# A change to a kernel

A Trainium2 kernel in raw Bass. Each change is traced through the code before it is run; then its result is given, and at the end why.

## The inputs

The reference program's inputs, by name, type and shape:

~~~text
x: float32 [16, 512, 256]
adj: int32 [16, 512, 512]
L0_gnn_attn_w: float32 [3, 512]
L0_gnn_attn_b: float32 [3]
L0_gnn_W1: float32 [3, 256, 1024]
L0_gnn_b1: float32 [3, 1024]
L0_gnn_W2: float32 [3, 1024, 256]
L0_gnn_b2: float32 [3, 256]
L0_gnn_g1: float32 [3, 256]
L0_gnn_beta1: float32 [3, 256]
L0_gnn_g2: float32 [3, 256]
L0_gnn_beta2: float32 [3, 256]
L1_gnn_W: float32 [256, 256]
L1_gnn_a: float32 [512, 1]
~~~

## The kernel

This version passes the check below. Parts that the changes do not touch are left out, as marked.

~~~python
from contextlib import ExitStack
import concourse.bass as bass
from concourse import mybir
F32 = mybir.dt.float32
F32R = mybir.dt.float32r
BF16 = mybir.dt.bfloat16
I32 = mybir.dt.int32
ALU = mybir.AluOpType
ACT = mybir.ActivationFunctionType
P = 128
EPS = 1e-5
SLOPE = 0.2
MASKED = -1e30
class Counted:
    def __init__(self, sem, per, unit):
        self.sem, self.per, self.unit = sem, per, unit
    def at(self, step, k=None):
        return step * (self.per * self.unit) + (self.per if k is None else k) * self.unit
def begun(value):
    return not isinstance(value, int) or value > 0
def gnn_program(nc, x, adj, attn_w, attn_b, W1, b1, W2, b2, g1, beta1, g2, beta2, Wl, al, out):
    B, N, D = x.shape
    LAYERS, _, F = W1.shape
    NC = N // P
    KC = D // P
    FC = F // P
    STEPS = 2 * LAYERS
    PAIRS = B // 2
    RING = 3
    LAST = LAYERS - 1
    BY_VECTOR = (1, 3, 4)
    BY_POOL = tuple(f for f in range(FC) if f not in BY_VECTOR)
    POOL_MASKED = NC - 1
    def lo_turn(f):
        return (1, BY_VECTOR.index(f) + 1) if f in BY_VECTOR else (0, BY_POOL.index(f) + 1)
    with ExitStack() as ctx:
        def sb(name, shape, dt):
            return ctx.enter_context(nc.sbuf_tensor(name, shape, dt))
        def sem(name, per=1, unit=1):
            return Counted(ctx.enter_context(nc.semaphore(name)), per, unit)
# ... lines 41 to 45 left out
        VECS = LAYERS * (FC + 2 * KC)
# ... lines 47 to 61 left out
        x_nat = sb("x_nat", [P, 2, NC, D + 1], F32)
# ... lines 63 to 71 left out
        mask_g = sb("mask_g", [P, NC, N], BF16)
        probs = sb("probs", [P, NC, N], F32)
        g_full = sb("g_full", [P, 2, N], F32)
        gelu_hi = sb("gelu_hi", [P, RING, N], F32R)
        gelu_lo = sb("gelu_lo", [P, RING, N], F32R)
        normed = sb("normed", [P, NC, D], F32)
        wh = sb("wh", [P, NC, D], F32)
        h_last = sb("h_last", [P, KC, N], F32)
        stats = sb("stats", [P, NC, 6], F32)
        mean_sum = sb("mean_sum", [P, NC], F32)
        mean_gap = sb("mean_gap", [P, NC], F32)
        squares = sb("squares", [P, NC], F32)
        gap_sq = sb("gap_sq", [P, NC], F32)
        mean = sb("mean", [P, NC], F32)
        var_eps = sb("var_eps", [P, NC], F32)
        rstd = sb("rstd", [P, NC], F32)
        s_i = sb("s_i", [P, NC], F32)
        s_j = sb("s_j", [P, NC], F32)
        s_j8 = sb("s_j8", [P, NC], F32)
        s_j2 = sb("s_j2", [P, NC], F32)
        s_max = sb("s_max", [P, NC], F32)
        sg_i = sb("sg_i", [P, NC], F32)
        sg_j = sb("sg_j", [P, NC], F32)
        sg_j8 = sb("sg_j8", [P, NC], F32)
        sg_low = sb("sg_low", [P, NC], F32)
        o_tmp = sb("o_tmp", [P, 2, D], F32)
        low_sb = sb("low_sb", [P, N], F32)
        top = sb("top", [P, NC], F32)
        high = sb("high", [P, NC], F32)
        low = sb("low", [P, NC], F32)
        r_sum = sb("r_sum", [P, NC], F32)
        col_max = sb("col_max", [P, NC], F32)
        col_neg = sb("col_neg", [P, NC], F32)
        col_sum = sb("col_sum", [P, NC], F32)
        col_r = sb("col_r", [P, NC], F32)
        h_full = probs[:, 0:KC, :]
        junk = h_last[:, :, :].rearrange("p k n -> p (k n)").bitcast(BF16)
        vec_rows = o_tmp[0:VECS, 0, 0:P]
        a_row = normed[:, 0:2, :]
        b2_two = wh[0:2, 0:LAYERS, :]
        ones_f = wh[0:2, LAYERS, 0:P]
        b2_round = h_last[0:2, :, :].rearrange("p k n -> p (k n)")[:, 0:LAYERS * D].bitcast(F32R).rearrange(
            "p (l d) -> p l d", l=LAYERS)
        def bank(name):
            return ctx.enter_context(nc.psum_tensor(name, [P, 512], F32))
        ps_u = [bank("ps_u0"), bank("ps_u1")]
        ps_d = [bank("ps_d0"), bank("ps_d1")]
        ps_a = [bank("ps_a0"), bank("ps_a1")]
# ... lines 120 to 125 left out
        vec_ready = sem("vec_ready")
        setup_v = sem("setup_v")
        x_loaded = [sem(f"x_loaded{side}", 1, 16) for side in range(2)]
        adj_loaded = [sem(f"adj_loaded{i}", NC // 2, 16) for i in range(2)]
        ln0_chain = sem("ln0_chain", 4)
        ln0_rstd = sem("ln0_rstd")
        ln0_apply = sem("ln0_apply")
        x0_ready = sem("x0_ready")
        self_added = sem("self_added", NC)
        nat_ready = sem("nat_ready", NC)
        mask_pe = sem("mask_pe", NC + 1)
        mask_ready = sem("mask_ready", NC + 1)
        s_ready = sem("s_ready")
# ... lines 139 to 146 left out
        agg_done = sem("agg_done", NC)
# ... lines 148 to 155 left out
        h_ready = sem("h_ready", KC)
# ... lines 157 to 169 left out
        lng_rstd = sem("lng_rstd")
        lng_apply = sem("lng_apply")
        g_tr = sem("g_tr", KC)
        g_act = sem("g_act", KC)
        wh_done = sem("wh_done", NC)
        wh_copy = sem("wh_copy", NC)
        sg_copy = sem("sg_copy", NC)
        sg_rows = sem("sg_rows")
        mask_g_ready = sem("mask_g_ready", 2)
        g_rows = sem("g_rows")
        g_low = sem("g_low")
        g_q = sem("g_q", NC)
        g_max = sem("g_max", NC)
        g_neg = sem("g_neg", NC)
# ... lines 184 to 197 left out
        SETUP = 4 + 4 * (LAYERS - 1) + 2 * KC
        SMALL = 10
        def staged(i):
            _, _, _, k, n = weight_loads[i]
            return stage[i % 2][:, 0:k * n].rearrange("p (k n) -> p k n", k=k)
        def each_pair(engine, body):
            body(0, True, PAIRS == 1)
            if PAIRS > 2:
                with engine.Fori(1, PAIRS - 1) as pair:
                    body(pair, False, False)
            if PAIRS > 1:
                body(PAIRS - 1, False, True)
# ... lines 210 to 244 left out
            def load_residual(pair, side):
                g = pair * 2 + side
                if begun(stored[side].at(pair - 1)):
                    sp.wait_ge(stored[side].sem, stored[side].at(pair - 1))
                sp.dma_start(x_res[:, side, :, :], x[g].rearrange("(c p) d -> p c d", p=P)).then_inc(res_loaded[side].sem, 16)
            def store(g, side):
                for c in range(NC):
                    sp.wait_ge(o_ready.sem, o_ready.at(g, c + 1))
                    sp.dma_start(out[g][c * P:(c + 1) * P, :], x_res[:, side, c, :]).then_inc(stored[side].sem, 16)
# ... lines 254 to 276 left out
        def _(pe):
            def columns_to_rows(dst, col):
                for c in range(NC):
                    last = pe.transpose(dst[:, c * P:(c + 1) * P], col[:, c:c + 1].broadcast_to([P, P]),
                                        ident[:, :])
                return last
# ... lines 283 to 293 left out
            def scores_row(n):
                pe.wait_ge(s_ready.sem, s_ready.at(n))
                columns_to_rows(ps_t[0], s_j).then_inc(sj_bc.sem, 1)
            def bound_rows(n):
                pe.wait_ge(row_chain.sem, row_chain.at(n))
                columns_to_rows(ps_t[0], low).then_inc(rows_bc.sem, 1)
                columns_to_rows(ps_t[1], high).then_inc(rows_bc.sem, 1)
            def attend_out(n, side, layer, g, late):
                if layer == 0:
                    pe.wait_ge(x0_ready.sem, x0_ready.at(g))
                else:
                    pe.wait_ge(x_ready.sem, x_ready.at(n - 2))
                for c in range(NC):
                    if c >= 2:
                        pe.wait_ge(y_ready.sem, y_ready.at(n, c - 1))
                    elif late is not None:
                        pe.wait_ge(o_leaky.sem, o_leaky.at(late, NC - 1 + c))
                    elif begun(y_ready.at(n - 1)):
                        pe.wait_ge(y_ready.sem, y_ready.at(n - 1))
                    for j in range(NC):
                        if c == 0:
                            pe.wait_ge(p_ready.sem, p_ready.at(n, j + 1))
                        last = pe.matmul(ps_a[c % 2][:, 0:D + 1], probs[:, j, c * P:(c + 1) * P], x_nat[:, side, j, :],
                                         start=(j == 0), stop=(j == NC - 1))
                    last.then_inc(agg_done.sem, 1)
            def turn_tokens(applied, turned, step):
                pe.wait_ge(applied.sem, applied.at(step))
                for k in range(KC):
                    for c in range(NC):
                        last = pe.transpose(ps_t[k][:, c * P:(c + 1) * P], normed[:, c, k * P:(k + 1) * P], ident[:, :])
                    last.then_inc(turned.sem, 1)
# ... lines 325 to 340 left out
            def up(n, layer, f):
                pe.wait_ge(gelu_done.sem, gelu_done.at(n, f - 1))
                lhs = slice(f * P, (f + 1) * P)
                terms = [(w, h, k) for k in range(KC) for w, h in ((w1_hi, h_hi), (w1_hi, h_lo), (w1_lo, h_hi))]
                for i, (w, h, k) in enumerate(terms):
                    last = pe.matmul(ps_u[f % 2][:, :], w[:, layer, k, lhs], h[:, k, :],
                                     start=(i == 0), stop=(i == len(terms) - 1))
                last.then_inc(u_done.sem, 1)
# ... lines 349 to 361 left out
            def down(n, layer, f):
                if f == 0:
                    residual(n, layer)
                by, turn = lo_turn(f)
                pe.wait_ge(lo_done[by].sem, lo_done[by].at(n, turn))
                r = f % RING
                for c in range(NC):
                    cols = (c % 2) * D
                    tok = slice(c * P, (c + 1) * P)
                    for i, (h, w) in enumerate(((gelu_hi, w2_hi), (gelu_hi, w2_lo), (gelu_lo, w2_hi))):
                        last = pe.matmul(ps_d[c // 2][:, cols:cols + D], h[:, r, tok], w[:, layer, f, :],
                                         start=False, stop=(f == FC - 1 and i == 2), skip_group_check=True)
                    if f == FC - 1 and c % 2 == 1:
                        last.then_inc(d_done.sem, 1)
                    if f < FC - 1 and c == NC - 1:
                        last.then_inc(d_used.sem, 1)
            def project(g, n):
                pe.wait_ge(g_act.sem, g_act.at(g))
                for c in range(NC):
                    if c >= 2:
                        pe.wait_ge(sg_copy.sem, sg_copy.at(g, c - 1))
                    else:
                        pe.wait_ge(y_ready.sem, y_ready.at(n, NC - 1 + c))
                    for k in range(KC):
                        last = pe.matmul(ps_a[c % 2][:, 0:D + 2], h_last[:, k, c * P:(c + 1) * P], w_last[:, k, :],
                                         start=(k == 0), stop=(k == KC - 1))
                    last.then_inc(wh_done.sem, 1)
            def final_rows(g):
                pe.wait_ge(sg_rows.sem, sg_rows.at(g))
                columns_to_rows(ps_a[1], sg_i)
                columns_to_rows(ps_a[0], sg_low).then_inc(g_rows.sem, 1)
            def final_out(g, chunks):
                pe.wait_ge(wh_scaled.sem, wh_scaled.at(g))
                for c in chunks:
                    if c >= 2:
                        pe.wait_ge(o_leaky.sem, o_leaky.at(g, c - 1))
                    for j in range(NC):
                        last = pe.matmul(ps_a[c % 2][:, 0:D], probs[:, j, c * P:(c + 1) * P], wh[:, j, :],
                                         start=(j == 0), stop=(j == NC - 1))
                    last.then_inc(o_done.sem, 1)
            pe.wait_ge(consts.sem, consts.at(2))
            pe.wait_ge(loaded.sem, loaded.at(SMALL - 1))
            pe.transpose(ps_t[0][:, 0:VECS], vec_rows, ident[0:VECS, 0:VECS]).then_inc(vec_tr.sem, 1)
            pe.wait_ge(vec_ready.sem, vec_ready.at(0))
# ... lines 406 to 414 left out
            pe.wait_ge(setup_v.sem, setup_v.at(SETUP - 1))
            def regular_slot(n, side, layer, late, prepare, graph_a, layer_a):
                up_first(n, layer)
                up(n, layer, 2)
# ... lines 419 to 453 left out
            def final_slot(n, side, layer, final, late, attend, graph_a, layer_a):
# ... lines 455 to 464 left out
                if late is not None:
                    mask_transposes(graph_a, 1, (4,))
                    final_out(late, range(NC))
                    pe.wait_ge(mask_ready.sem, mask_ready.at(graph_a, NC + 1))
                    scores_row(n + 1)
                up(n, layer, 4)
# ... lines 471 to 479 left out
                    pe.wait_ge(q_ready.sem, q_ready.at(n + 1))
                turn_tokens(lng_apply, g_tr, final)
                down(n, layer, 4)
                if attend:
                    attend_out(n + 1, 1 - side, layer_a, graph_a, late)
                project(final, n + 1 if attend else n)
                up(n, layer, 7)
                down(n, layer, 5)
                final_rows(final)
                down(n, layer, 6)
                if attend:
                    turn_tokens(ln1_apply, h_tr, n + 1)
                down(n, layer, 7)
            def pair_body(pair, first, last):
                for n, side, layer, final, prepare, attend, layer_a in slots(pair, first, last):
# ... lines 495 to 508 left out
        def _(act):
            def mask_copies(g, side, chunks):
                if begun(mask_g_ready.at(g - 2)):
                    act.wait_ge(mask_g_ready.sem, mask_g_ready.at(g - 2))
                for c in chunks:
                    act.wait_ge(mask_pe.sem, mask_pe.at(g, c + 1))
                    src = ps_t[c % 2][:, :].bitcast(BF16)[:, 0:N].rearrange("p (j i) -> p j i", i=P)
                    dst = mask_t[:, side, :, c * P:(c + 1) * P] if c < NC else diag_t[:, side, :, :]
                    act.activation(dst, src, ACT.Copy).then_inc(mask_ready.sem, 1)
            def low_row(n):
                act.wait_ge(rows_bc.sem, rows_bc.at(n, 1))
                act.activation(low_sb[:, :], ps_t[0][:, :], ACT.Copy).then_inc(low_ready.sem, 1)
            def exps(n):
                for j in range(NC):
                    if j < POOL_MASKED:
                        act.wait_ge(q_masked[0].sem, q_masked[0].at(n, j + 1))
                    else:
                        act.wait_ge(q_masked[1].sem, q_masked[1].at(n, j - POOL_MASKED + 1))
                    act.activation(probs[:, j, :], probs[:, j, :], ACT.Exp, bias=s_j2[:, j:j + 1]).then_inc(p_ready.sem, 1)
            def h_split(n, layer):
                for k in range(KC):
                    act.wait_ge(h_tr.sem, h_tr.at(n, k + 1))
                    act.activation(h_hi[:, k, :], ps_t[k][:, :], ACT.Identity,
                                   bias=beta1_col[:, layer, k:k + 1], scale=g1_col[:, layer, k:k + 1]).then_inc(hi_ready.sem, 1)
                    act.activation(h_full[:, k, :], ps_t[k][:, :], ACT.Identity, bias=beta1_col[:, layer, k:k + 1],
                                   scale=g1_col[:, layer, k:k + 1]).then_inc(h_act.sem, 1)
            def gelu(n, layer, f):
                act.wait_ge(u_done.sem, u_done.at(n, f + 1))
                by, turn = lo_turn((f - 2) % FC)
                step = n if f >= 2 else n - 1
                if begun(lo_done[by].at(step, turn)):
                    act.wait_ge(lo_done[by].sem, lo_done[by].at(step, turn))
                act.activation(g_full[:, f % 2, :], ps_u[f % 2][:, :], ACT.Gelu, bias=b1_col[:, layer, f:f + 1])
                if f >= RING:
                    act.wait_ge(d_used.sem, d_used.at(n, f - RING + 1))
                act.activation(gelu_hi[:, f % RING, :], ps_u[f % 2][:, :], ACT.Gelu,
                               bias=b1_col[:, layer, f:f + 1]).then_inc(gelu_done.sem, 1)
            def final_h(g):
                for k in range(KC):
                    act.wait_ge(g_tr.sem, g_tr.at(g, k + 1))
                    act.activation(h_last[:, k, :], ps_t[k][:, :], ACT.Relu).then_inc(g_act.sem, 1)
            def final_wh(g):
                for c in range(NC):
                    act.wait_ge(wh_done.sem, wh_done.at(g, c + 1))
                    act.activation(wh[:, c, :], ps_a[c % 2][:, 0:D], ACT.Copy).then_inc(wh_copy.sem, 1)
            def final_low(g):
                act.wait_ge(g_rows.sem, g_rows.at(g))
                act.activation(low_sb[:, :], ps_a[0][:, :], ACT.Copy).then_inc(g_low.sem, 1)
            def final_exps(g):
                for j in range(NC):
                    act.wait_ge(g_neg.sem, g_neg.at(g, j + 1))
                    act.activation(probs[:, j, :], probs[:, j, :], ACT.Exp, bias=col_neg[:, j:j + 1],
                                   accum_out=col_sum[:, j:j + 1]).then_inc(g_exp.sem, 1)
            act.wait_ge(vec_tr.sem, vec_tr.at(0))
            act.activation(vec_col[:, :], ps_t[0][:, 0:VECS], ACT.Copy).then_inc(vec_ready.sem, 1)
            act.wait_ge(vec_ready.sem, vec_ready.at(0))
            mask_copies(0, 0, range(NC + 1))
            low_row(0)
            exps(0)
            h_split(0, 0)
            mask_copies(1, 1, range(NC + 1))
            def pair_body(pair, first, last):
                for n, side, layer, final, prepare, attend, layer_a in slots(pair, first, last):
                    late = pair * 2 - 2 + side if layer == 0 and not first else None
# ... lines 573 to 577 left out
                        mask_copies(masks_y, 1, (0, 1))
                    if late is not None:
                        final_exps(late)
                    gelu(n, layer, 2)
                    if masks_y is not None:
                        mask_copies(masks_y, 1, (2, 3))
                    gelu(n, layer, 3)
                    if masks_y is not None:
                        mask_copies(masks_y, 1, (4,))
                    gelu(n, layer, 4)
                    if attend:
                        low_row(n + 1)
                        exps(n + 1)
                    if final is not None:
                        final_h(final)
                    gelu(n, layer, 5)
                    gelu(n, layer, 6)
                    if final is not None:
                        final_wh(final)
                    if masks_x is not None:
                        mask_copies(masks_x, 0, (0, 1))
                    gelu(n, layer, 7)
                    if masks_x is not None:
                        mask_copies(masks_x, 0, (2, 3, 4))
                    if final is not None:
                        final_low(final)
                    if attend:
                        h_split(n + 1, layer_a)
            each_pair(act, pair_body)
            final_exps(B - 2)
            final_h(B - 1)
            final_wh(B - 1)
# ... lines 610 to 612 left out
        def _(dve):
            def norm_stats(source, chain, idx):
                for c in range(NC):
                    last = dve.bn_stats(stats[:, c, :], source(c))
                last.then_inc(chain.sem, 1)
                variance(chain, idx)
            def variance(chain, idx):
# ... lines 620 to 626 left out
                dve.scalar_tensor_tensor(out=gap_sq[:, :], in0=mean_gap[:, :], scalar=0.25,
                                         in1=mean_gap[:, :], op0=ALU.mult, op1=ALU.mult).then_inc(chain.sem, 1)
                dve.wait_ge(chain.sem, chain.at(idx, 3))
                dve.scalar_tensor_tensor(out=var_eps[:, :], in0=squares[:, :], scalar=1.0 / D,
# ... lines 631 to 638 left out
            def prepare_masks(g, side):
                for c in range(NC):
                    blk = slice(c * P, (c + 1) * P)
                    dve.wait_ge(adj_loaded[c % 2].sem, adj_loaded[c % 2].at(g, c // 2 + 1))
                    dve.tensor_scalar(mask_nat[:, side, c, :], adj_in[:, c % 2, :], 0.0, MASKED, ALU.is_le, ALU.mult)
                    dve.tensor_scalar(diag_nat[:, c, :], adj_in[:, c % 2, blk], 0.0, MASKED, ALU.is_le, ALU.mult)
                    dve.tensor_tensor(adj_self[:, :], adj_in[:, c % 2, blk], ident[:, :], ALU.add).then_inc(self_added.sem, 1)
                    dve.wait_ge(self_added.sem, self_added.at(g, c + 1))
                    dve.tensor_scalar(mask_nat[:, side, c, blk], adj_self[:, :], 0.0, MASKED,
                                      ALU.is_le, ALU.mult).then_inc(nat_ready.sem, 1)
                    dve.wait_ge(nat_ready.sem, nat_ready.at(g, c + 1))
            def prepare_x(g, side, pair, meanwhile=None):
                dve.wait_ge(x_loaded[side].sem, x_loaded[side].at(pair))
                norm_stats(lambda c: x_nat[:, side, c, 0:D], ln0_chain, g)
                if meanwhile is not None:
                    gelu_rest(meanwhile, 1)
                dve.wait_ge(ln0_rstd.sem, ln0_rstd.at(g))
                for c in range(NC):
                    last = dve.tensor_scalar(x_nat[:, side, c, 0:D], x_nat[:, side, c, 0:D], mean[:, c:c + 1],
                                             rstd[:, c:c + 1], ALU.subtract, ALU.mult)
                last.then_inc(ln0_apply.sem, 1)
                dve.wait_ge(ln0_apply.sem, ln0_apply.at(g))
                dve.tensor_scalar(x_nat[:, side, :, 0:D], x_nat[:, side, :, 0:D], 0.0, None, ALU.max).then_inc(x0_ready.sem, 1)
                dve.wait_ge(x0_ready.sem, x0_ready.at(g))
            def token_dots(source, row_i, row_j, init_i, init_j, to_i, to_j):
                for c in range(NC):
                    dve.tensor_tensor_reduce(junk[:, 2 * c * D:(2 * c + 1) * D], source(c), row_i, 1.0, init_i,
                                             ALU.mult, ALU.add, to_i[:, c:c + 1])
                    last = dve.tensor_tensor_reduce(junk[:, (2 * c + 1) * D:(2 * c + 2) * D], source(c), row_j, 1.0,
                                                    init_j, ALU.mult, ALU.add, to_j[:, c:c + 1])
                return last
            def neighbour_max(n, side):
                dve.wait_ge(sj_bc.sem, sj_bc.at(n))
                dve.tensor_scalar(s_j8[:, :], s_j[:, :], 1.0 - SLOPE, None, ALU.mult)
                dve.tensor_scalar(s_j2[:, :], s_j[:, :], SLOPE, None, ALU.mult)
                for c in range(NC):
                    last = dve.tensor_tensor_reduce(junk[:, c * N:(c + 1) * N], ps_t[0][:, :], mask_nat[:, side, c, :],
                                                    1.0, -3e38, ALU.add, ALU.max, s_max[:, c:c + 1])
                last.then_inc(max_ready.sem, 1)
                dve.wait_ge(max_ready.sem, max_ready.at(n))
                dve.tensor_tensor(high[:, :], s_i[:, :], s_max[:, :], ALU.add).then_inc(row_chain.sem, 1)
                dve.wait_ge(row_chain.sem, row_chain.at(n, 1))
                dve.scalar_tensor_tensor(out=top[:, :], in0=high[:, :], scalar=SLOPE, in1=high[:, :],
                                         op0=ALU.mult, op1=ALU.max).then_inc(row_chain.sem, 1)
                dve.wait_ge(row_chain.sem, row_chain.at(n, 2))
                dve.tensor_tensor(high[:, :], s_i[:, :], top[:, :], ALU.subtract)
                dve.scalar_tensor_tensor(out=low[:, :], in0=s_i[:, :], scalar=SLOPE, in1=top[:, :],
                                         op0=ALU.mult, op1=ALU.subtract).then_inc(row_chain.sem, 1)
            def bounded_scores(n, side, graph_before=None):
                dve.wait_ge(low_ready.sem, low_ready.at(n))
                dve.wait_ge(rows_bc.sem, rows_bc.at(n))
                if begun(agg_done.at(n - 1)):
                    dve.wait_ge(agg_done.sem, agg_done.at(n - 1))
                if begun(h_ready.at(n - 1)):
                    dve.wait_ge(h_ready.sem, h_ready.at(n - 1))
                if graph_before is not None:
                    dve.wait_ge(o_done.sem, o_done.at(graph_before))
                for j in range(NC):
                    dve.scalar_tensor_tensor(out=probs[:, j, :], in0=ps_t[1][:, :], scalar=s_j8[:, j:j + 1],
                                             in1=low_sb[:, :], op0=ALU.add, op1=ALU.max).then_inc(q_ready.sem, 1)
                for j in range(POOL_MASKED, NC):
                    dve.wait_ge(q_ready.sem, q_ready.at(n, j + 1))
                    dve.tensor_tensor(probs[:, j, :], probs[:, j, :], mask_t[:, side, j, :],
                                      ALU.add).then_inc(q_masked[1].sem, 1)
            def attention_sum(n, side):
                for c in range(NC):
                    dve.wait_ge(agg_done.sem, agg_done.at(n, c + 1))
                    dve.reciprocal(r_sum[:, c:c + 1], ps_a[c % 2][:, D:D + 1]).then_inc(rsum_ready.sem, 1)
                    dve.wait_ge(rsum_ready.sem, rsum_ready.at(n, c + 1))
                    dve.scalar_tensor_tensor(out=normed[:, c, :], in0=ps_a[c % 2][:, 0:D],
                                             scalar=r_sum[:, c:c + 1], in1=x_nat[:, side, c, 0:D],
                                             op0=ALU.mult, op1=ALU.add).then_inc(y_ready.sem, 1)
                    dve.wait_ge(y_ready.sem, y_ready.at(n, c + 1))
                    last = dve.bn_stats(stats[:, c, :], normed[:, c, :])
                last.then_inc(ln1_chain.sem, 1)
                variance(ln1_chain, n)
            def attention_norm(n):
                norm_apply(lambda c: normed[:, c, :], ln1_rstd, n, ln1_apply)
            def h_rest(n):
                for k in range(KC):
                    dve.wait_ge(h_act.sem, h_act.at(n, k + 1))
                    dve.tensor_tensor(h_lo[:, k, :], h_full[:, k, :],
                                      h_hi[:, k, :].bitcast(F32), ALU.subtract).then_inc(h_ready.sem, 1)
            def gelu_rest(n, f):
                dve.wait_ge(gelu_done.sem, gelu_done.at(n, f + 1))
                dve.tensor_tensor(gelu_lo[:, f % RING, :], g_full[:, f % 2, :],
                                  gelu_hi[:, f % RING, :].bitcast(F32), ALU.subtract).then_inc(lo_done[1].sem, 1)
            def ff_norm(n):
                def source(c):
                    return ps_d[c // 2][:, (c % 2) * D:(c % 2 + 1) * D]
                for c in range(NC):
                    if c % 2 == 0:
                        dve.wait_ge(d_done.sem, d_done.at(n, c // 2 + 1))
                    last = dve.bn_stats(stats[:, c, :], source(c))
                last.then_inc(ln2_chain.sem, 1)
                variance(ln2_chain, n)
                dve.wait_ge(ln2_rstd.sem, ln2_rstd.at(n))
                for c in range(NC):
                    last = dve.tensor_scalar(normed[:, c, :], source(c), mean[:, c:c + 1], rstd[:, c:c + 1],
                                             ALU.subtract, ALU.mult)
                    if c % 2 == 1:
                        last.then_inc(ln2_apply.sem, 1)
                dve.wait_ge(ln2_apply.sem, ln2_apply.at(n))
            def layer_scores(n, layer, side):
                def source(c):
                    return x_nat[:, side, c, 0:D] if layer == 0 else normed[:, c, :]
                token_dots(source, attn_row[:, layer, 0, :], attn_row[:, layer, 1, :],
                           bias_col[:, 0, layer:layer + 1], 0.0 if layer == 0 else bias_col[:, 1, layer:layer + 1],
                           s_i, s_j).then_inc(s_ready.sem, 1)
                dve.wait_ge(s_ready.sem, s_ready.at(n))
            def final_norm(g, n, side):
                dve.wait_ge(x_ready.sem, x_ready.at(n))
                norm_stats(lambda c: x_res[:, side, c, :], lng_chain, g)
            def final_apply(g, side):
                norm_apply(lambda c: x_res[:, side, c, :], lng_rstd, g, lng_apply)
            def final_mask(g, side):
                dve.tensor_copy(mask_g[:, :, :], mask_t[:, side, :, :]).then_inc(mask_g_ready.sem, 1)
                dve.wait_ge(mask_g_ready.sem, mask_g_ready.at(g, 1))
                for c in range(NC):
                    last = dve.tensor_copy(mask_g[:, c, c * P:(c + 1) * P], diag_t[:, side, c, :])
                last.then_inc(mask_g_ready.sem, 1)
                dve.wait_ge(mask_g_ready.sem, mask_g_ready.at(g, 2))
            def final_scores(g):
                for c in range(NC):
                    dve.wait_ge(wh_copy.sem, wh_copy.at(g, c + 1))
                    dve.tensor_copy(sg_i[:, c:c + 1], ps_a[c % 2][:, D:D + 1])
                    dve.tensor_copy(sg_j[:, c:c + 1], ps_a[c % 2][:, D + 1:D + 2]).then_inc(sg_copy.sem, 1)
                dve.wait_ge(sg_copy.sem, sg_copy.at(g))
                dve.tensor_scalar(sg_j8[:, :], sg_j[:, :], 1.0 - SLOPE, None, ALU.mult)
                dve.tensor_scalar(sg_low[:, :], sg_i[:, :], SLOPE, None, ALU.mult).then_inc(sg_rows.sem, 1)
                dve.wait_ge(sg_rows.sem, sg_rows.at(g))
            def final_bounded(g, n):
                dve.wait_ge(g_low.sem, g_low.at(g))
                dve.wait_ge(g_rows.sem, g_rows.at(g))
                dve.wait_ge(h_ready.sem, h_ready.at(n))
                def scores(j):
                    dve.scalar_tensor_tensor(out=probs[:, j, :], in0=ps_a[1][:, :], scalar=sg_j8[:, j:j + 1],
                                             in1=low_sb[:, :], op0=ALU.add, op1=ALU.max).then_inc(g_q.sem, 1)
                def negate(j):
                    dve.wait_ge(g_max.sem, g_max.at(g, j + 1))
                    dve.tensor_scalar(col_neg[:, j:j + 1], col_max[:, j:j + 1], -1.0, None, ALU.mult).then_inc(g_neg.sem, 1)
                scores(0)
                for j in range(NC):
                    dve.wait_ge(g_q.sem, g_q.at(g, j + 1))
                    if j + 1 < NC:
                        scores(j + 1)
                    else:
                        negate(j - 1)
                    dve.tensor_tensor_reduce(probs[:, j, :], probs[:, j, :], mask_g[:, j, :], 1.0,
                                             -3e38, ALU.add, ALU.max, col_max[:, j:j + 1]).then_inc(g_max.sem, 1)
                    if 1 <= j < NC - 1:
                        negate(j - 1)
                negate(NC - 1)
            def final_scale(g):
                dve.wait_ge(g_exp.sem, g_exp.at(g))
                dve.reciprocal(col_r[:, :], col_sum[:, :]).then_inc(g_r.sem, 1)
                dve.wait_ge(g_r.sem, g_r.at(g))
                for c in range(NC):
                    last = dve.tensor_scalar(wh[:, c, :], wh[:, c, :], col_r[:, c:c + 1], None, ALU.mult)
                last.then_inc(wh_scaled.sem, 1)
            def final_leaky(g, chunks):
                for c in chunks:
                    dve.wait_ge(o_done.sem, o_done.at(g, c + 1))
                    if c >= 2:
                        dve.wait_ge(o_ready.sem, o_ready.at(g, c - 1))
                    dve.tensor_scalar(o_tmp[:, c % 2, :], ps_a[c % 2][:, 0:D], SLOPE, None, ALU.mult).then_inc(o_low.sem, 1)
                    dve.wait_ge(o_low.sem, o_low.at(g, c + 1))
                    dve.tensor_tensor(o_tmp[:, c % 2, :], ps_a[c % 2][:, 0:D], o_tmp[:, c % 2, :],
                                      ALU.max).then_inc(o_leaky.sem, 1)
            def parts(i):
                dve.wait_ge(weights_in[i % 2].sem, weights_in[i % 2].at(i // 2))
                _, hi, lo, _, _ = weight_loads[i]
                dve.tensor_copy(hi, staged(i)).then_inc(split_w.sem, 1)
                dve.wait_ge(split_w.sem, split_w.at(2 * i))
                dve.tensor_tensor(lo, staged(i), hi.bitcast(F32), ALU.subtract).then_inc(split_w.sem, 1)
            dve.wait_ge(loaded.sem, loaded.at(SMALL - 1))
            dve.wait_ge(consts.sem, consts.at(2))
            count = [0]
            def step(instruction):
                instruction.then_inc(setup_v.sem, 1)
                count[0] += 1
                dve.wait_ge(setup_v.sem, setup_v.at(count[0] - 1))
# ... lines 821 to 832 left out
                for t in range(2):
                    step(dve.tensor_tensor_reduce(junk[:, D:2 * D], w_last[:, k, 0:D], a_row[:, t, :], 1.0, 0.0, ALU.mult,
                                                  ALU.add, w_last[:, k, D + t:D + t + 1]))
            assert count[0] == SETUP
            prepare_masks(0, 0)
            prepare_x(0, 0, 0)
            layer_scores(0, 0, 0)
            for i in range(len(weight_loads)):
                parts(i)
            dve.wait_ge(split_w.sem, split_w.at(2 * len(weight_loads) - 1))
            neighbour_max(0, 0)
            bounded_scores(0, 0)
            attention_sum(0, 0)
# ... lines 846 to 848 left out
            def pair_body(pair, first, last):
                for n, side, layer, final, prepare, attend, layer_a in slots(pair, first, last):
# ... lines 851 to 856 left out
                        ff_norm(n - 1)
                    if attend and layer_a == 0:
                        prepare_x(graph_a, other, pair + side, n)
                    if late is not None and side == 0:
                        final_scale(late)
                    if attend:
                        layer_scores(n + 1, layer_a, other)
                    if not (attend and layer_a == 0):
                        gelu_rest(n, 1)
                    if late is not None and side == 1:
                        final_scale(late)
                    if late is not None and side == 0:
                        final_leaky(late, range(NC))
                    if late is not None and side == 1:
                        final_leaky(late, (0, 1))
                    if attend:
                        neighbour_max(n + 1, other)
                    if late is not None and side == 1:
                        final_leaky(late, (2, 3))
                    gelu_rest(n, 3)
                    if final is not None:
                        final_norm(final, n - 1, other)
                    if attend:
                        bounded_scores(n + 1, other, late)
                    if final is not None:
                        final_apply(final, other)
# ... lines 883 to 885 left out
                    if prepare is not None:
                        prepare_masks(prepare, side)
                    if attend:
                        attention_sum(n + 1, other)
                        attention_norm(n + 1)
                    if final is not None:
                        final_scores(final)
                    if attend:
                        h_rest(n + 1)
                    if final is not None:
                        final_bounded(final, n + 1 if attend else n)
            each_pair(dve, pair_body)
            final_mask(B - 1, 1)
            ff_norm(B * LAYERS - 1)
            final_scale(B - 2)
            final_leaky(B - 2, range(NC))
            final_norm(B - 1, B * LAYERS - 1, 1)
            final_apply(B - 1, 1)
            final_scores(B - 1)
            final_bounded(B - 1, B * LAYERS - 1)
            final_scale(B - 1)
            final_leaky(B - 1, range(NC))
        @block.gpsimd
        def _(pool):
            def inverse_root(chain, idx, done):
                pool.wait_ge(chain.sem, chain.at(idx))
                pool.tensor_tensor(rstd[:, :], var_eps[:, :], minus_half[:, :], ALU.pow).then_inc(done.sem, 1)
            def layer_input(n, side, layer, step=None):
                pool.wait_ge(ln2_apply.sem, ln2_apply.at(n))
                row = g2_row[:, layer:layer + 1, :].broadcast_to([P, NC, D])
                if layer < LAST:
                    target = x_nat[:, side, :, 0:D]
                    pool.tensor_tensor(target, normed[:, :, :], row, ALU.mult).then_inc(x_scaled.sem, 1)
                    pool.wait_ge(x_scaled.sem, x_scaled.at(n))
                    shift = beta2_row[:, layer:layer + 1, :].broadcast_to([P, NC, D])
                    pool.tensor_tensor(target, target, shift, ALU.add).then_inc(x_ready.sem, 1)
                else:
                    pool.tensor_tensor(normed[:, :, :], normed[:, :, :], row, ALU.mult).then_inc(x_scaled.sem, 1)
                    if step is not None:
                        gelu_rest(step, 2)
# ... lines 926 to 934 left out
            def gelu_rest(n, f):
                pool.wait_ge(gelu_done.sem, gelu_done.at(n, f + 1))
                pool.tensor_tensor(gelu_lo[:, f % RING, :], g_full[:, f % 2, :],
                                   gelu_hi[:, f % RING, :].bitcast(F32), ALU.subtract).then_inc(lo_done[0].sem, 1)
            def mask_scores(n, side):
                for j in range(POOL_MASKED):
                    pool.wait_ge(q_ready.sem, q_ready.at(n, j + 1))
                    pool.tensor_tensor(probs[:, j, :], probs[:, j, :], mask_t[:, side, j, :],
                                       ALU.add).then_inc(q_masked[0].sem, 1)
            def final_add(g, side):
                for c in range(NC):
                    pool.wait_ge(o_leaky.sem, o_leaky.at(g, c + 1))
                    pool.tensor_tensor(x_res[:, side, c, :], x_res[:, side, c, :], o_tmp[:, c % 2, :],
                                       ALU.add).then_inc(o_ready.sem, 1)
# ... lines 949 to 999 left out
_INS = ["x", "adj", "L0_gnn_attn_w", "L0_gnn_attn_b", "L0_gnn_W1", "L0_gnn_b1", "L0_gnn_W2", "L0_gnn_b2",
        "L0_gnn_g1", "L0_gnn_beta1", "L0_gnn_g2", "L0_gnn_beta2", "L1_gnn_W", "L1_gnn_a"]
def kernel(**inputs):
# ... lines 1003 to 1007 left out
    for name in _INS:
        array = np.ascontiguousarray(inputs[name])
        arrays[f"{name}_dram"] = array
        args.append(nc.dram_tensor(f"{name}_dram", array.shape, mybir.dt.from_np(array.dtype),
                                   kind="ExternalInput").ap())
    out = nc.dram_tensor("out_dram", arrays["x_dram"].shape, F32, kind="ExternalOutput").ap()
# ... lines 1014 to 1017 left out
~~~

## The check

Each version is built for the chip and then run in the instruction-level simulator with its race detector on. The run must end, and the outputs must be finite and agree with the reference within bounds. A version can fail by a data race, a semaphore race, a deadlock, NaN or inf, wrong values, a read of memory that it has not written, or a refusal by the build. The simulator fills memory that was never written with NaN and refuses most reads of bytes that still belong to an earlier tile. The race detector takes semaphore waits and drains, with what follows from them, as order. Queue order serves between TensorE's matmuls and transposes, except in the row-tile case below; on another engine it does not order a compute instruction's write after an earlier compute instruction's read, whatever the distance. It also counts as data races, when nothing orders them, two engines on one PSUM bank and 32-partition quadrant, reads included; two matmuls from different row tiles of one tiling mode into one bank and quadrant; and two Pool instructions in which different Q7 cores both read or both write the same 16 partitions, the cores being counted from each operand's start partition. A wait on an engine's compute instruction covers its earlier compute instructions. Most reads of SBUF or PSUM bytes last written under another tensor's name are refused, padding included.

## Change 1, to the kernel above

~~~diff
--- before.py
+++ after.py
@@ -75,7 +75,7 @@
         gelu_hi = sb("gelu_hi", [P, RING, N], F32R)
         gelu_lo = sb("gelu_lo", [P, RING, N], F32R)
         normed = sb("normed", [P, NC, D], F32)
-        wh = sb("wh", [P, NC, D], F32)
+        wh = sb("wh", [P, NC, D + 2], F32)
         h_last = sb("h_last", [P, KC, N], F32)
         stats = sb("stats", [P, NC, 6], F32)
         mean_sum = sb("mean_sum", [P, NC], F32)
@@ -90,10 +90,8 @@
         s_j8 = sb("s_j8", [P, NC], F32)
         s_j2 = sb("s_j2", [P, NC], F32)
         s_max = sb("s_max", [P, NC], F32)
-        sg_i = sb("sg_i", [P, NC], F32)
-        sg_j = sb("sg_j", [P, NC], F32)
         sg_j8 = sb("sg_j8", [P, NC], F32)
-        sg_low = sb("sg_low", [P, NC], F32)
+        x0_shift = sb("x0_shift", [P, NC], F32)
         o_tmp = sb("o_tmp", [P, 2, D], F32)
         low_sb = sb("low_sb", [P, N], F32)
         top = sb("top", [P, NC], F32)
@@ -104,11 +102,11 @@
         col_neg = sb("col_neg", [P, NC], F32)
         col_sum = sb("col_sum", [P, NC], F32)
         col_r = sb("col_r", [P, NC], F32)
-        h_full = probs[:, 0:KC, :]
+        h_full = h_last
         junk = h_last[:, :, :].rearrange("p k n -> p (k n)").bitcast(BF16)
         vec_rows = o_tmp[0:VECS, 0, 0:P]
         a_row = normed[:, 0:2, :]
-        b2_two = wh[0:2, 0:LAYERS, :]
+        b2_two = wh[0:2, 0:LAYERS, 0:D]
         ones_f = wh[0:2, LAYERS, 0:P]
         b2_round = h_last[0:2, :, :].rearrange("p k n -> p (k n)")[:, 0:LAYERS * D].bitcast(F32R).rearrange(
             "p (l d) -> p l d", l=LAYERS)
@@ -129,7 +127,7 @@
         adj_loaded = [sem(f"adj_loaded{i}", NC // 2, 16) for i in range(2)]
         ln0_chain = sem("ln0_chain", 4)
         ln0_rstd = sem("ln0_rstd")
-        ln0_apply = sem("ln0_apply")
+        ln0_shift = sem("ln0_shift")
         x0_ready = sem("x0_ready")
         self_added = sem("self_added", NC)
         nat_ready = sem("nat_ready", NC)
@@ -173,8 +171,7 @@
         g_act = sem("g_act", KC)
         wh_done = sem("wh_done", NC)
         wh_copy = sem("wh_copy", NC)
-        sg_copy = sem("sg_copy", NC)
-        sg_rows = sem("sg_rows")
+        sg_scaled = sem("sg_scaled")
         mask_g_ready = sem("mask_g_ready", 2)
         g_rows = sem("g_rows")
         g_low = sem("g_low")
@@ -379,7 +376,7 @@
                 pe.wait_ge(g_act.sem, g_act.at(g))
                 for c in range(NC):
                     if c >= 2:
-                        pe.wait_ge(sg_copy.sem, sg_copy.at(g, c - 1))
+                        pe.wait_ge(wh_copy.sem, wh_copy.at(g, c - 1))
                     else:
                         pe.wait_ge(y_ready.sem, y_ready.at(n, NC - 1 + c))
                     for k in range(KC):
@@ -387,16 +384,15 @@
                                          start=(k == 0), stop=(k == KC - 1))
                     last.then_inc(wh_done.sem, 1)
             def final_rows(g):
-                pe.wait_ge(sg_rows.sem, sg_rows.at(g))
-                columns_to_rows(ps_a[1], sg_i)
-                columns_to_rows(ps_a[0], sg_low).then_inc(g_rows.sem, 1)
+                pe.wait_ge(wh_copy.sem, wh_copy.at(g))
+                columns_to_rows(ps_a[1], wh[:, :, D]).then_inc(g_rows.sem, 1)
             def final_out(g, chunks):
                 pe.wait_ge(wh_scaled.sem, wh_scaled.at(g))
                 for c in chunks:
                     if c >= 2:
                         pe.wait_ge(o_leaky.sem, o_leaky.at(g, c - 1))
                     for j in range(NC):
-                        last = pe.matmul(ps_a[c % 2][:, 0:D], probs[:, j, c * P:(c + 1) * P], wh[:, j, :],
+                        last = pe.matmul(ps_a[c % 2][:, 0:D], probs[:, j, c * P:(c + 1) * P], wh[:, j, 0:D],
                                          start=(j == 0), stop=(j == NC - 1))
                     last.then_inc(o_done.sem, 1)
             pe.wait_ge(consts.sem, consts.at(2))
@@ -483,9 +479,9 @@
                 if attend:
                     attend_out(n + 1, 1 - side, layer_a, graph_a, late)
                 project(final, n + 1 if attend else n)
+                final_rows(final)
                 up(n, layer, 7)
                 down(n, layer, 5)
-                final_rows(final)
                 down(n, layer, 6)
                 if attend:
                     turn_tokens(ln1_apply, h_tr, n + 1)
@@ -515,6 +511,12 @@
                     src = ps_t[c % 2][:, :].bitcast(BF16)[:, 0:N].rearrange("p (j i) -> p j i", i=P)
                     dst = mask_t[:, side, :, c * P:(c + 1) * P] if c < NC else diag_t[:, side, :, :]
                     act.activation(dst, src, ACT.Copy).then_inc(mask_ready.sem, 1)
+            def input_apply(g, side):
+                act.wait_ge(ln0_shift.sem, ln0_shift.at(g))
+                for c in range(NC):
+                    last = act.activation(x_nat[:, side, c, 0:D], x_nat[:, side, c, 0:D], ACT.Relu,
+                                          bias=x0_shift[:, c:c + 1], scale=rstd[:, c:c + 1])
+                last.then_inc(x0_ready.sem, 1)
             def low_row(n):
                 act.wait_ge(rows_bc.sem, rows_bc.at(n, 1))
                 act.activation(low_sb[:, :], ps_t[0][:, :], ACT.Copy).then_inc(low_ready.sem, 1)
@@ -550,10 +552,10 @@
             def final_wh(g):
                 for c in range(NC):
                     act.wait_ge(wh_done.sem, wh_done.at(g, c + 1))
-                    act.activation(wh[:, c, :], ps_a[c % 2][:, 0:D], ACT.Copy).then_inc(wh_copy.sem, 1)
+                    act.activation(wh[:, c, :], ps_a[c % 2][:, 0:D + 2], ACT.Copy).then_inc(wh_copy.sem, 1)
             def final_low(g):
                 act.wait_ge(g_rows.sem, g_rows.at(g))
-                act.activation(low_sb[:, :], ps_a[0][:, :], ACT.Copy).then_inc(g_low.sem, 1)
+                act.activation(low_sb[:, :], ps_a[1][:, :], ACT.Copy, scale=SLOPE).then_inc(g_low.sem, 1)
             def final_exps(g):
                 for j in range(NC):
                     act.wait_ge(g_neg.sem, g_neg.at(g, j + 1))
@@ -563,6 +565,7 @@
             act.activation(vec_col[:, :], ps_t[0][:, 0:VECS], ACT.Copy).then_inc(vec_ready.sem, 1)
             act.wait_ge(vec_ready.sem, vec_ready.at(0))
             mask_copies(0, 0, range(NC + 1))
+            input_apply(0, 0)
             low_row(0)
             exps(0)
             h_split(0, 0)
@@ -581,6 +584,8 @@
                     gelu(n, layer, 2)
                     if masks_y is not None:
                         mask_copies(masks_y, 1, (2, 3))
+                    if attend and layer_a == 0:
+                        input_apply(pair * 2 + 1 + side, 1 - side)
                     gelu(n, layer, 3)
                     if masks_y is not None:
                         mask_copies(masks_y, 1, (4,))
@@ -594,13 +599,12 @@
                     gelu(n, layer, 6)
                     if final is not None:
                         final_wh(final)
+                        final_low(final)
                     if masks_x is not None:
                         mask_copies(masks_x, 0, (0, 1))
                     gelu(n, layer, 7)
                     if masks_x is not None:
                         mask_copies(masks_x, 0, (2, 3, 4))
-                    if final is not None:
-                        final_low(final)
                     if attend:
                         h_split(n + 1, layer_a)
             each_pair(act, pair_body)
@@ -653,13 +657,8 @@
                 if meanwhile is not None:
                     gelu_rest(meanwhile, 1)
                 dve.wait_ge(ln0_rstd.sem, ln0_rstd.at(g))
-                for c in range(NC):
-                    last = dve.tensor_scalar(x_nat[:, side, c, 0:D], x_nat[:, side, c, 0:D], mean[:, c:c + 1],
-                                             rstd[:, c:c + 1], ALU.subtract, ALU.mult)
-                last.then_inc(ln0_apply.sem, 1)
-                dve.wait_ge(ln0_apply.sem, ln0_apply.at(g))
-                dve.tensor_scalar(x_nat[:, side, :, 0:D], x_nat[:, side, :, 0:D], 0.0, None, ALU.max).then_inc(x0_ready.sem, 1)
-                dve.wait_ge(x0_ready.sem, x0_ready.at(g))
+                dve.scalar_tensor_tensor(out=x0_shift[:, :], in0=mean[:, :], scalar=-1.0, in1=rstd[:, :],
+                                         op0=ALU.mult, op1=ALU.mult).then_inc(ln0_shift.sem, 1)
             def token_dots(source, row_i, row_j, init_i, init_j, to_i, to_j):
                 for c in range(NC):
                     dve.tensor_tensor_reduce(junk[:, 2 * c * D:(2 * c + 1) * D], source(c), row_i, 1.0, init_i,
@@ -689,8 +688,6 @@
                 dve.wait_ge(rows_bc.sem, rows_bc.at(n))
                 if begun(agg_done.at(n - 1)):
                     dve.wait_ge(agg_done.sem, agg_done.at(n - 1))
-                if begun(h_ready.at(n - 1)):
-                    dve.wait_ge(h_ready.sem, h_ready.at(n - 1))
                 if graph_before is not None:
                     dve.wait_ge(o_done.sem, o_done.at(graph_before))
                 for j in range(NC):
@@ -719,6 +716,7 @@
                     dve.wait_ge(h_act.sem, h_act.at(n, k + 1))
                     dve.tensor_tensor(h_lo[:, k, :], h_full[:, k, :],
                                       h_hi[:, k, :].bitcast(F32), ALU.subtract).then_inc(h_ready.sem, 1)
+                dve.wait_ge(h_ready.sem, h_ready.at(n))
             def gelu_rest(n, f):
                 dve.wait_ge(gelu_done.sem, gelu_done.at(n, f + 1))
                 dve.tensor_tensor(gelu_lo[:, f % RING, :], g_full[:, f % 2, :],
@@ -739,9 +737,11 @@
                     if c % 2 == 1:
                         last.then_inc(ln2_apply.sem, 1)
                 dve.wait_ge(ln2_apply.sem, ln2_apply.at(n))
-            def layer_scores(n, layer, side):
+            def layer_scores(n, layer, side, g):
                 def source(c):
                     return x_nat[:, side, c, 0:D] if layer == 0 else normed[:, c, :]
+                if layer == 0:
+                    dve.wait_ge(x0_ready.sem, x0_ready.at(g))
                 token_dots(source, attn_row[:, layer, 0, :], attn_row[:, layer, 1, :],
                            bias_col[:, 0, layer:layer + 1], 0.0 if layer == 0 else bias_col[:, 1, layer:layer + 1],
                            s_i, s_j).then_inc(s_ready.sem, 1)
@@ -758,19 +758,12 @@
                     last = dve.tensor_copy(mask_g[:, c, c * P:(c + 1) * P], diag_t[:, side, c, :])
                 last.then_inc(mask_g_ready.sem, 1)
                 dve.wait_ge(mask_g_ready.sem, mask_g_ready.at(g, 2))
-            def final_scores(g):
-                for c in range(NC):
-                    dve.wait_ge(wh_copy.sem, wh_copy.at(g, c + 1))
-                    dve.tensor_copy(sg_i[:, c:c + 1], ps_a[c % 2][:, D:D + 1])
-                    dve.tensor_copy(sg_j[:, c:c + 1], ps_a[c % 2][:, D + 1:D + 2]).then_inc(sg_copy.sem, 1)
-                dve.wait_ge(sg_copy.sem, sg_copy.at(g))
-                dve.tensor_scalar(sg_j8[:, :], sg_j[:, :], 1.0 - SLOPE, None, ALU.mult)
-                dve.tensor_scalar(sg_low[:, :], sg_i[:, :], SLOPE, None, ALU.mult).then_inc(sg_rows.sem, 1)
-                dve.wait_ge(sg_rows.sem, sg_rows.at(g))
             def final_bounded(g, n):
                 dve.wait_ge(g_low.sem, g_low.at(g))
                 dve.wait_ge(g_rows.sem, g_rows.at(g))
-                dve.wait_ge(h_ready.sem, h_ready.at(n))
+                dve.tensor_scalar(sg_j8[:, :], wh[:, :, D + 1], 1.0 - SLOPE, None, ALU.mult).then_inc(sg_scaled.sem, 1)
+                dve.wait_ge(sg_scaled.sem, sg_scaled.at(g))
+                dve.wait_ge(agg_done.sem, agg_done.at(n))
                 def scores(j):
                     dve.scalar_tensor_tensor(out=probs[:, j, :], in0=ps_a[1][:, :], scalar=sg_j8[:, j:j + 1],
                                              in1=low_sb[:, :], op0=ALU.add, op1=ALU.max).then_inc(g_q.sem, 1)
@@ -794,7 +787,7 @@
                 dve.reciprocal(col_r[:, :], col_sum[:, :]).then_inc(g_r.sem, 1)
                 dve.wait_ge(g_r.sem, g_r.at(g))
                 for c in range(NC):
-                    last = dve.tensor_scalar(wh[:, c, :], wh[:, c, :], col_r[:, c:c + 1], None, ALU.mult)
+                    last = dve.tensor_scalar(wh[:, c, 0:D], wh[:, c, 0:D], col_r[:, c:c + 1], None, ALU.mult)
                 last.then_inc(wh_scaled.sem, 1)
             def final_leaky(g, chunks):
                 for c in chunks:
@@ -836,7 +829,7 @@
             assert count[0] == SETUP
             prepare_masks(0, 0)
             prepare_x(0, 0, 0)
-            layer_scores(0, 0, 0)
+            layer_scores(0, 0, 0, 0)
             for i in range(len(weight_loads)):
                 parts(i)
             dve.wait_ge(split_w.sem, split_w.at(2 * len(weight_loads) - 1))
@@ -860,12 +853,15 @@
                     if late is not None and side == 0:
                         final_scale(late)
                     if attend:
-                        layer_scores(n + 1, layer_a, other)
+                        layer_scores(n + 1, layer_a, other, graph_a)
                     if not (attend and layer_a == 0):
                         gelu_rest(n, 1)
+                    if final is not None and late is None:
+                        gelu_rest(n, 3)
                     if late is not None and side == 1:
                         final_scale(late)
                     if late is not None and side == 0:
+                        gelu_rest(n, 3)
                         final_leaky(late, range(NC))
                     if late is not None and side == 1:
                         final_leaky(late, (0, 1))
@@ -873,7 +869,8 @@
                         neighbour_max(n + 1, other)
                     if late is not None and side == 1:
                         final_leaky(late, (2, 3))
-                    gelu_rest(n, 3)
+                    if final is None:
+                        gelu_rest(n, 3)
                     if final is not None:
                         final_norm(final, n - 1, other)
                     if attend:
@@ -889,11 +886,9 @@
                         attention_sum(n + 1, other)
                         attention_norm(n + 1)
                     if final is not None:
-                        final_scores(final)
+                        final_bounded(final, n + 1 if attend else n)
                     if attend:
                         h_rest(n + 1)
-                    if final is not None:
-                        final_bounded(final, n + 1 if attend else n)
             each_pair(dve, pair_body)
             final_mask(B - 1, 1)
             ff_norm(B * LAYERS - 1)
@@ -901,7 +896,6 @@
             final_leaky(B - 2, range(NC))
             final_norm(B - 1, B * LAYERS - 1, 1)
             final_apply(B - 1, 1)
-            final_scores(B - 1)
             final_bounded(B - 1, B * LAYERS - 1)
             final_scale(B - 1)
             final_leaky(B - 1, range(NC))
~~~

### Trace

1. Hunks in order.
- `wh` becomes `[P, NC, D + 2]`.
- `sg_i`, `sg_j`, `sg_low` go and `x0_shift` comes.
- `h_full` moves from `probs[:, 0:KC, :]` to `h_last`, which `junk` also views; `b2_two` is cut to `0:D`.
- Semaphore `ln0_apply` becomes `ln0_shift`; `sg_copy` and `sg_rows` go; `sg_scaled` comes.
- PE: `project` waits `wh_copy`; `final_rows` writes only `ps_a[1]`, from `wh[:, :, D]`, and moves ahead of `up(7)`; `final_out` reads `wh[..., 0:D]`.
- ACT: new `input_apply`; `final_wh` copies D+2 columns; `final_low` reads `ps_a[1]` with `scale=SLOPE` and moves ahead of `gelu(7)`.
- DVE: `prepare_x` only forms the shift; an `h_ready` wait leaves `bounded_scores`, and one enters `h_rest`; `layer_scores` waits `x0_ready`; `final_scores` goes; `final_bounded` scales `wh[:, :, D + 1]`, waits `agg_done`, and precedes `h_rest`; `gelu_rest(n, 3)` moves in final slots.

2. Shapes. With the two banks per pair and `FC` up to 8, the code implies D = 256, N = 512, NC = 4, KC = 2. `wh` grows by 4·2·4 = 32 bytes per partition, so no space question arises. `wh[:, :, D]` is [128, 4] with step 258; `col[:, c:c+1]` is one fp32 column in SBUF, broadcast as before. The ACT copy reads `ps_a[c % 2][:, 0:258]`, exactly what `project` writes. Columns D and D+1 of `wh` are first written by `final_wh`. `b2_two` is no longer contiguous; the left-out setup lines use it, and its partner `b2_round` is 3-D, so a 3-D use fits.

3. Arithmetic of the input norm. `x0_shift = (mean * -1) * rstd`, then Relu(x·rstd + shift) equals max((x − mean)·rstd, 0). The Trainium skill's page on ScalarE allows scale and bias as [P, 1] pointers, and `h_split` already uses both. `final_low` gives SLOPE·s_i broadcast to rows, which the old `sg_low` transpose gave. `sg_j8` is 0.8 times column D+1. All values match.

4. Does `input_apply` race on `x_nat`, `rstd` or `x0_shift`? The DVE `bn_stats` reads come before `ln0_shift`, which ACT awaits. Pool's `rstd` write comes before it too, because DVE waited `ln0_rstd`. Pool's next write to `rstd` waits a chain that DVE starts after `layer_scores`, which waits `x0_ready.at(g)`. Between the two, only `final_scale` may run, and it touches `col_r` and `wh`. PE's `attend_out` waits `x0_ready.at(g)` as well. The next write of `mean` or `x0_shift` follows that same DVE wait. The graph index `pair * 2 + 1 + side` gives 1 for pair 0 side 0, 2 for pair 0 side 1, and 3 for pair 1 side 0, matching the alternation.

5. Does ACT's new place create a cycle? At start ACT runs `mask_copies(0, 0, ...)` first; those need PE transposes of masks that DVE made before `prepare_x`. The PE start lines are left out. `final_slot` puts masks before `scores_row`, and both share `ps_t`. In a slot, `input_apply` follows `gelu(2)`. It needs `ln0_shift`, behind DVE's `gelu_rest(n, 1)`, which needs gelu 1 only. `final_scale(late)` on side 0 sits before `layer_scores` and needs `final_exps`, which ACT runs before `gelu(2)`. On side 1 it sits after `layer_scores`, and ACT does not wait on it before `input_apply`. No loop appears in printed lines.

6. `h_full` in `h_last`. ACT's `h_split` writes after `h_tr`. That PE increment follows `project`, the PE reader of `h_last`, and follows `ln1_apply`, hence DVE's `junk` writes in `neighbour_max`. `h_rest` reads after `h_act`. The next DVE writer is `token_dots` through `junk`; queue order would not cover this write after a read, and the added `dve.wait_ge(h_ready.sem, h_ready.at(n))` does. For n = 0 it waits 2, for n = 1 it waits 4. `final_h` writes after `g_tr`, behind DVE's `lng_apply`, later than both `junk` uses. After `project`, DVE waits `g_rows` before any further `junk`.

7. `probs` without the `h_ready` waits. It no longer holds `h_full`. `bounded_scores` still waits `agg_done.at(n - 1)` and `o_done`. In `final_bounded`, the PE readers are `attend_out`, covered by `agg_done.at(n)`, and an older `final_out`: `final_leaky` consumed all its `o_done`, in the tail also.

8. `ps_a` banks in the final path. `project` c = 0 waits `y_ready` 3 and c = 1 waits 4, so DVE has finished each bank. c = 2 waits `wh_copy` 1 and c = 3 waits 2: ACT was the only reader once `final_scores` went. `final_rows` waits `wh_copy` 4, then writes bank `ps_a[1]`. ACT reads it after `g_rows`. DVE reads it after `g_low`, so ACT and DVE never overlap there. The next PE write to `ps_a` is behind `p_ready` from a later `bounded_scores`, or behind `wh_scaled`.

9. `wh`, `low_sb`, `sg_j8`. `final_bounded` reads `wh[:, :, D + 1]` after `g_low`, an ACT instruction later than `final_wh`. The new `sg_j8` is awaited through `sg_scaled`, and its former readers through `g_q`. `final_wh` overwrites `wh` after `wh_done`, which follows `final_out(late)` on PE. `low_sb` is rewritten after `g_rows`, which follows `y_ready` and thus `bounded_scores`.

10. Reordering of `final_rows`, `final_low` and `final_bounded`. PE waits for four `wh_copy`; ACT reaches `final_wh` after gelu 6. The old `project` at c = 2 waited `sg_copy`, which needed the same `final_wh`, so nothing new is demanded. `final_low` now needs only `g_rows`, which PE gives before `up(7)`. DVE's `final_bounded` needs no later ACT or PE step. Then gelu 7, `down(5)`, `down(6)`, `h_tr` and `h_split` proceed without it.

11. `gelu_rest(n, 3)` before `final_leaky`. It needs gelu 3, which waits `d_used.at(n, 1)`, i.e. `down(n, layer, 0)`. Is that before `final_out(late, range(NC))`, which waits `o_leaky`? The lines before are left out. Yet ACT copies mask chunk 4 only after gelu 3, and PE waits `mask_ready.at(graph_a, NC + 1)` inside the same block. Had `down(0)` come after the block, the version that passes would hang. So `down(0)` and `up(3)` precede it, and the new order is served. For `late is None`, the move precedes `neighbour_max`; only a `bound_rows` ahead of `up(3)` or `down(0)` could close a loop, and no printed line shows one.

12. Count of `gelu_rest(n, 3)`. Final without late: once. Final with late on side 0: once. No final: once at the old place. A duplicate needs late on side 0 without a final; in the alternation, the first slot of a later pair finalises the previous pair's side 1. The turns 1, 3, 4 of `lo_done[1]` keep their order.

13. Weighing. No printed line gives a race, a wrong value or a cycle. The riskiest access is `token_dots` writing `junk` over `h_full`, closed by the new `h_ready` wait at the end of `h_rest`. What remains is the hidden PE order at start and in slots without `late`. The forecast is a pass.

Verdict before the run: it passes the check (chance of passing: 84 in 100).

### Result

The version passed the check.

## Why change 1 passed

A near version deadlocked:

~~~text
DeadlockException: Deadlock detected!
simulate(): machine quiescent with 58 timeline(s) still parked — deadlock:
  core 0 I-10873: parked on SemWait { wait: SyncWait { sync_type: semaphore, id: 154, ant_name: Some("lng_chain"), wait_mode: sem_ge_imm, wait_value: Some(60), wait_reg: None }, receive_overhead_ns: 35 }
  core 0 I-327: parked on SemWait { wait: SyncWait { sync_type: semaphore, id: 174, ant_name: Some("o_ready"), wait_mode: sem_ge_imm, wait_value: Some(57), wait_reg: None }, receive_overhead_ns: 0 }
[cut]
~~~

From that version to this one:

~~~diff
--- before.py
+++ after.py
@@ -855,8 +855,8 @@
                     if attend:
                         layer_scores(n + 1, layer_a, other, graph_a)
+                    if not (attend and layer_a == 0):
+                        gelu_rest(n, 1)
                     if final is not None and late is None:
                         gelu_rest(n, 3)
-                    if not (attend and layer_a == 0):
-                        gelu_rest(n, 1)
                     if late is not None and side == 1:
                         final_scale(late)
~~~

The order that could break is on the Vector queue, in a slot with a final graph and no late one. `gelu_rest(n, 3)` waits for ACT's `gelu(n, layer, 3)`. That function first takes `lo_turn((f - 2) % FC)`. For f = 3 this is chunk 1, which Vector owns, turn 1, so ACT waits `lo_done[1].at(n, 1)`. Only Vector's `gelu_rest(n, 1)` raises that count. This version keeps `gelu_rest(n, 1)` ahead of `gelu_rest(n, 3)`.

The near version swapped them. Vector then waits for gelu 3 while ACT waits for chunk 1's remainder behind it. Where the next attention is layer 0, `prepare_x` had already issued chunk 1, so only a slot without that path hangs. `o_ready` 57 is 14·4 + 1, the first chunk of graph 14. `lng_chain` 60 fits graph 14 too, if it counts 4 per graph like `ln0_chain` (its declaration is left out). `final_norm`, which raises it, stands behind the blocked `gelu_rest(n, 3)`. That is likely the last slot of the last pair, since `slots` is not printed. The cut message names neither blocked gelu wait; the cycle comes from the code.

On a chip. No chip run of this version is shown, and a pass in the simulator leaves that open.

The trace in hindsight. The forecast was right, but the order that matters was never traced. Step 11 follows only `d_used` for gelu 3 and omits its wait on `lo_done[1].at(n, 1)`. Its "only a `bound_rows` ahead of `up(3)` or `down(0)` could close a loop" is false: `gelu_rest(n, 3)` ahead of `gelu_rest(n, 1)` closes one. Step 12's "turns 1, 3, 4" is false: chunks 1, 3, 4 have turns 1, 2, 3. Step 10's "nothing new is demanded" is false: `up(7)` now stands behind four `wh_copy`, where `project` formerly needed two `sg_copy`; this is harmless, since ACT gives them without gelu 7. Steps 5, 10, 11 and 12 lean on left-out slot lines; the result settles their doubt about hidden PE order.

To carry over. When a chunk's work is moved earlier on one queue, list every wait of the producer it depends on, including buffer-reuse waits that point back to an earlier chunk on the same queue, and check each conditional path that issues that earlier chunk.
